# A change to a kernel

A Trainium2 kernel in raw Bass. Each change is traced through the code before it is run; then its result is given, and at the end why.

## The inputs

From the reference program:

~~~python
kernel_name = 'mk_flamingo_gated_d2_seqx_r4_6a0ac6'
~~~

The reference program's inputs, by name, type and shape:

~~~text
x: float32 [8, 512, 256]
ctx_1024: float32 [8, 512, 256]
mask_Bx1xS2_if1: int32 [8, 1, 512]
g_xattn: float32 [2]
g_ffn: float32 [2]
L0_xattn_wq: float32 [256, 256]
L0_xattn_bq: float32 [256]
L0_xattn_wk: float32 [256, 256]
L0_xattn_bk: float32 [256]
L0_xattn_wv: float32 [256, 256]
L0_xattn_bv: float32 [256]
L0_xattn_wo: float32 [256, 256]
L0_xattn_bo: float32 [256]
L0_ffn_wg: float32 [256, 8]
L0_ffn_fc1_w: float32 [8, 1024, 256]
L0_ffn_fc1_b: float32 [8, 1024]
L0_ffn_fc2_w: float32 [8, 1024, 256]
L0_ffn_fc2_b: float32 [8, 256]
L0_ffn_ln_gamma: float32 [256]
L0_ffn_ln_beta: float32 [256]
L1_xattn_q_map: float32 [256, 256]
L1_xattn_k_map: float32 [256, 256]
L1_xattn_v_map: float32 [256, 256]
L1_xattn_output_map: float32 [256, 256]
L1_ffn_weight: float32 [256, 256]
L1_ffn_bias: float32 [256]
~~~

## The kernel

This version passes the check below. Parts that the changes do not touch are left out, as marked.

~~~python
from contextlib import ExitStack
import concourse.bass as bass
from concourse import mybir
F32 = mybir.dt.float32
BF16 = mybir.dt.bfloat16
F32R = mybir.dt.float32r
I32 = mybir.dt.int32
ACT = mybir.ActivationFunctionType
ALU = mybir.AluOpType
AX = mybir.AxisListType
ds = bass.ds
P = 128
B, SEQ, D = 8, 512, 256
TPB = SEQ // P
NT = B * TPB
N = B * SEQ
KD = D // P
H, DH = 16, 16
G, HG = 4, 4
E, FF = 8, 1024
# ... lines 21 to 26 left out
TILES = CHUNK // P
# ... lines 28 to 68 left out
        self.sem, self.k = sem, 0
# ... lines 70 to 72 left out
def build(nc, a, out, stop=99):
    ctx = ExitStack()
    with ctx:
        S = Shared()
        S.nc, S.a, S.out, S.w = nc, a, out, {}
        S.sem = lambda name: ctx.enter_context(nc.semaphore(name))
        S.stage_sems, S.sems_ctx = [], ExitStack()
        def sb(name, shape, dt=F32):
            return ctx.enter_context(nc.sbuf_tensor(name, shape, dt))
# ... lines 82 to 84 left out
        S.X = sb("X", [P, NT, D])
        S.BIG = sb("BIG", [P, NT, D])
        S.ident = sb("ident", [P, P])
        S.identb = sb("identb", [P, P], BF16)
        S.onesb = sb("onesb", [P, P], BF16)
        S.triu = sb("triu", [P, P], BF16)
        S.rank8 = sb("rank8", [P, E])
        S.half = sb("half", [P, TPB])
        S.tg = sb("tg", [P, 4])
        S.w0 = sb("w0", [P, 4, KD, D])
# ... lines 95 to 98 left out
        S.w["wg"] = sb("wg", [P, KD, E])
# ... lines 100 to 103 left out
        S.b1T = sb("b1T", [P, E * KF])
        S.idx = sb("idx", [P, 2, NT])
        S.gate = sb("gate", [P, 2, NT])
        S.logit = sb("logit", [P, NT, E])
        S.slot_get = sb("slot_get", [P, SLOTS], I32)
        S.slot_put = sb("slot_put", [P, SLOTS], I32)
        S.amax = sb("amax", [P, B])
        S.wscale, S.wrscale = sb("wscale", [P, 1]), sb("wrscale", [P, 1])
        S.wquant = sb("wquant", [P, KD, D], BF16)
        S.qs = [dram(f"qs{l}", (H, 2, DH, N)) for l in range(2)]
        S.ks = [dram(f"ks{l}", (H, 2, DH, N)) for l in range(2)]
        S.key_centre = [dram(f"key_centre{l}", (8, N)) for l in range(2)]
        S.query_centre = dram("query_centre", (8, SEQ))
        S.outs = [dram(f"outs{l}", (B * G, HG, 32, SEQ)) for l in range(2)]
        S.normed = dram("normed", (N, D))
        S.ytok = dram("ytok", (E * CAP + 2 * N, D))
# ... lines 120 to 135 left out
    for sem in S.stage_sems:
        e.sem_clear(sem)
    S.stage_sems = []
# ... lines 139 to 152 left out
class Norm:
    def __init__(self, S, sb, sem, n="", sets=2):
        self.S, self.sets = S, sets
# ... lines 156 to 161 left out
    def stats(self, e, b, j, src):
        if past(b * TPB):
            e.wait_ge(self.agg, b * TPB)
        for t in range(TPB):
            e.bn_stats(self.stats6[:, t, :], src[:, t, :]).then_inc(self.stated, 1)
        if past((b + 1) * TPB):
            e.wait_ge(self.stated, (b + 1) * TPB)
        for t in range(TPB):
            e.bn_aggr(self.mv[j][:, t, :], self.stats6[:, t, :]).then_inc(self.agg, 1)
# ... lines 171 to 187 left out
        self.shifted = sem("shifted")
# ... lines 189 to 195 left out
    def activate(self, e, b, src, dst):
        j = b % 2
        e.wait_ge(self.shifted, 2 * b + 2)
        for t in range(TPB):
            e.activation(dst[:, t, :], src[:, t, :], ACT.Identity, bias=self.shift[j][:, t:t + 1],
                         scale=self.rstd[j][:, t:t + 1]).then_inc(self.normed, 1)
    def wait(self, e, b):
        if past((b + 1) * TPB):
            e.wait_ge(self.normed, (b + 1) * TPB)
# ... lines 205 to 216 left out
        self.S, self.l, self.ctx = S, l, ExitStack()
        sb = lambda name, shape, dt=F32: self.ctx.enter_context(S.nc.sbuf_tensor(f"i{l}_{name}", shape, dt))
# ... lines 219 to 225 left out
        self.room = sb("room", [P, 8, KD * SEQ])
        self.blank = S.sem(f"i{l}_blank")
        self.ld = [S.sem(f"i{l}_ld{j}") for j in range(EARLY_GROUPS)]
# ... lines 229 to 275 left out
class Ahead:
    def __init__(self, inputs, banks, sem):
        self.inputs, self.banks = inputs, banks
        self.made, self.taken, self.parted, self.turned, self.moved = (
            sem(f"ahead_{x}") for x in ("made", "taken", "parted", "turned", "moved"))
# ... lines 281 to 290 left out
    def turn(self, e):
        halves, whole = max_halves(self.inputs.nparts[0]), max_whole(self.inputs.nmax[0])
        e.wait_ge(self.taken, UNITS)
        e.tensor_copy(halves[:, :, 0, :], whole).then_inc(self.parted, 1)
        e.wait_ge(self.parted, 1)
        e.tensor_tensor(halves[:, :, 1, :], whole, halves[:, :, 0, :], ALU.subtract).then_inc(self.parted, 1)
        e.wait_ge(self.parted, 2)
        e.transpose(self.inputs.nT[0][:, :], self.inputs.nparts[0][:, :].bitcast(F32)).then_inc(self.turned, 1)
# ... lines 299 to 316 left out
        out, src = moves[m]
# ... lines 318 to 326 left out
class Projection:
    def __init__(self, sem, name, dst, full, parts, stored, steps=1):
        self.name, self.dst, self.full, self.parts, self.stored, self.steps = name, dst, full, parts, stored, steps
        self.depth = len(parts)
        self.done, self.taken, self.high, self.low = (sem(f"{x}_{name}") for x in ("done", "taken", "high", "low"))
    def cut_high(self, e, b, evictions):
        e.wait_ge(self.taken, (b + 1) * evictions)
        if b >= self.depth:
            e.wait_ge(self.stored[b % self.depth], 64 * (b // self.depth))
        e.activation(self.parts[b % self.depth][HI], self.full[:, :, :], ACT.Copy).then_inc(self.high, 1)
    def cut_low(self, e, b):
        hi, lo = self.parts[b % self.depth]
        e.wait_ge(self.high, b + 1)
        e.tensor_tensor(lo, self.full[:, :, :], hi, ALU.subtract).then_inc(self.low, 1)
# ... lines 341 to 354 left out
def project_values(e, out, w, src, which=range(TPB)):
# ... lines 356 to 367 left out
def project(S):
    nc, a = S.nc, S.a
    S.values = values = Values(S, 0)
    S.inputs = inputs = Inputs(S, 0)
    ctx, sb, ps, sem = scope(S, "p")
    with ctx:
        cT = [sb(f"cT{p}", [P, KD, SEQ], F32R) for p in ("hi", "lo")]
        hn = S.BIG[:, 2 * TPB:3 * TPB, :]
        hT = [sb(f"hT{p}", [P, KD, SEQ], F32R) for p in ("hi", "lo")]
# ... lines 377 to 384 left out
        nb = Norm(S, sb, sem)
        nb.use_shift(sb, sem)
# ... lines 387 to 389 left out
        pC, pH = ps("pC", [P, KD, SEQ]), ps("pH", [P, KD, SEQ])
        pJ = [ps(f"pJ{j}", [P, KD, SEQ]) for j in range(2)]
        ahead = Ahead(inputs, (pC, pH), sem)
        one, counted = sem("one"), sem("counted")
        S.ld_c, S.ld_x = [sem(f"first_c{j}") for j in range(2)], [sem(f"ld_x{j}") for j in range(3)]
        S.ld_m, S.ld_small = [sem(f"ld_m{j}") for j in range(2)], sem("ld_small")
# ... lines 396 to 399 left out
        ld, st = sem("ld"), sem("st")
# ... lines 401 to 420 left out
        with nc.Block() as block:
            @block.sync
            def _(e):
# ... lines 424 to 450 left out
                for b in range(B):
# ... lines 452 to 463 left out
                    if b == 1:
                        for w, src in (("wq1", "L1_xattn_q_map"), ("wk1", "L1_xattn_k_map"),
                                       ("wv1", "L1_xattn_v_map"), ("wo1", "L1_xattn_output_map"), ("wg", "L0_ffn_wg")):
                            e.dma_start(S.w[w][:, :, :], a[src].rearrange("(k p) o -> p k o", p=P)).then_inc(ld, 16)
                        for w, src in (("gamma_b", "L0_ffn_ln_gamma"), ("beta_b", "L0_ffn_ln_beta"), ("fb_b", "L1_ffn_bias")):
                            e.dma_start(S.w[w][:, :], a[src].rearrange("(o n) -> o n", o=1).broadcast_to([P, D])).then_inc(ld, 16)
# ... lines 470 to 473 left out
                e.wait_ge(ld, 16 * 8)
            @block.tensor
            def _(e):
                def turn_context(b):
                    if b > B - ROUNDS_AHEAD:
                        e.wait_ge(ahead.taken, 2 * (b - B + ROUNDS_AHEAD) - 1)
# ... lines 480 to 485 left out
                    turn(e, S, pC, context_buffer(S, b)).then_inc(turned_c, 1)
                def turn_tokens(b):
                    nb.wait(e, b)
                    if b:
                        e.wait_ge(low_h, b)
                    if b > B - ROUNDS_AHEAD:
                        e.wait_ge(ahead.taken, 2 * (b - B + ROUNDS_AHEAD))
                    turn(e, S, pH, hn).then_inc(turned_h, 1)
# ... lines 494 to 506 left out
                for b in range(B):
# ... lines 508 to 530 left out
                    e.wait_ge(k0.taken, (b + 1) * KD)
                    project_heads(e, q0_bank(b), w["q0"], hT).then_inc(q0.done, 1)
# ... lines 533 to 537 left out
                e.transpose(pb, b1raw[:, :], S.ident[0:E * KF, 0:E * KF]).then_inc(tr, 1)
# ... lines 539 to 569 left out
            def _(e):
                load_weight(e, 2, "L0_xattn_wv", ld_raw["v0"])
                load_weight(e, 0, "L0_xattn_wq", ld_raw["q0"])
                def high_weight(n, j):
                    e.wait_ge(tr, n + 1)
                    if j == "v0":
                        e.activation(w[j][HI], columns(pw[j]), ACT.Copy).then_inc(whi, 1)
                    else:
                        e.activation(dims_first(w[j][HI], True), dims_first(columns(pw[j]), False), ACT.Copy,
                                     scale=0.25 if j == "q0" else 1.0).then_inc(whi, 1)
                def high_context(b):
# ... lines 581 to 583 left out
                    e.activation(cT[HI][:, :, :], pC[:, :, :], ACT.Copy).then_inc(high_c, 1)
                def high_tokens(b):
# ... lines 586 to 588 left out
                    e.activation(hT[HI][:, :, :], pH[:, :, :], ACT.Copy).then_inc(high_h, 1)
                def normalise(b):
                    if b:
                        e.wait_ge(turned_h, b)
                    nb.activate(e, b, S.X[:, tiles(b), :], hn)
# ... lines 594 to 605 left out
                e.activation(bq4[:, :], S.w["bq"][:, :], ACT.Copy, scale=0.25).then_inc(one, 1)
                e.wait_ge(one, 1)
                normalise(0)
                for b in range(B):
# ... lines 610 to 614 left out
                    e.activation(values.of(b), by_head(as_tokens(v0_bank(b))), ACT.Copy).then_inc(v_taken, 1)
# ... lines 616 to 620 left out
                e.activation(S.tg[:, :], gl[:, :], ACT.Tanh).then_inc(ev, 1)
                e.wait_ge(tr, 5)
                e.activation(S.w["wo0"], columns(pw["o0"]), ACT.Copy).then_inc(ev, 1)
                e.activation(S.b1T[:, :], pb, ACT.Copy).then_inc(ev, 1)
# ... lines 625 to 627 left out
            def _(e):
                def mask(b):
                    e.wait_ge(S.ld_m[b % 2], 16 * (b // 2 + 1))
                    if b:
                        e.wait_ge(k0.taken, b * KD)
                    e.tensor_scalar(mb[:, :], mask_buffer(S, b), 0.0, None, ALU.not_equal).then_inc(mke, 1)
                def stats(b):
                    e.wait_ge(S.ld_x[b if b < 2 else b // 4 * 2], 16 if b < 2 else 32)
                    if b >= 2:
                        e.wait_ge(nb.shifted, 2 * b - 2)
                        nb.wait(e, b - 2)
                    nb.stats(e, b, b % 2, S.X[:, tiles(b), :])
                def low_queries(b):
                    hi, lo = q0.parts[b % 2]
                    for t in range(KD):
                        e.wait_ge(q0.high, b * KD + t + 1)
                        e.scalar_tensor_tensor(out=lo[:, t, :], in0=q0_bank(b)[:, t, :], scalar=bq4[:, t:t + 1], in1=hi[:, t, :],
                                               op0=ALU.add, op1=ALU.subtract).then_inc(q0.low, 1)
# ... lines 646 to 648 left out
                def low_tokens(b):
                    e.wait_ge(high_h, b + 1)
                    e.tensor_tensor(hT[LO][:, :, :], pH[:, :, :], hT[HI][:, :, :], ALU.subtract).then_inc(low_h, 1)
# ... lines 652 to 668 left out
                e.tensor_scalar(mf[:, 0, :], mi, 0.0, -1.0, ALU.not_equal, ALU.add).then_inc(c.up(), 1)
# ... lines 670 to 683 left out
                for b in range(B):
# ... lines 685 to 691 left out
                    for t in range(KD):
                        e.scalar_tensor_tensor(out=k0.full[:, t, :], in0=k0_bank(b)[:, t, :], scalar=S.w["bk"][:, t:t + 1],
                                               in1=mb[:, :], op0=ALU.add, op1=ALU.mult).then_inc(k0.taken, 1)
# ... lines 695 to 709 left out
                ahead.turn(e)
# ... lines 711 to 714 left out
                e.tensor_tensor(S.w["bo_b"][:, :], S.w["bo_b"][:, :], pv, ALU.add).then_inc(widened, 1)
def out_rows(S, b, g):
    r, kd = (g % 2) * HALF, g // 2
    return S.BIG[r:r + HALF, b * TPB + kd * KD:b * TPB + (kd + 1) * KD, :].rearrange("p t d -> p (t d)")
def attended(S, b, k, t):
    return S.BIG[:, b * TPB + k * KD:b * TPB + (k + 1) * KD, :].rearrange("p t d -> p (t d)")[:, t * P:(t + 1) * P]
EARLY_BATCHES = 6
SCALED_AHEAD = 3
EARLY, LATE = range(2)
class Division:
    ROWS = slice(0, EARLY_BATCHES * H), slice(EARLY_BATCHES * H, B * H)
    def __init__(self, S, l):
        self.S, self.ctx = S, ExitStack()
        sb = lambda name, shape, dt=F32: self.ctx.enter_context(S.nc.sbuf_tensor(f"d{l}_{name}", shape, dt))
# ... lines 729 to 737 left out
    def invert(self, e, part):
        batches = (EARLY_BATCHES, B - EARLY_BATCHES)[part]
        e.wait_ge(self.back[part], 2 * 16 * G * batches)
        e.reciprocal(self.rec[self.ROWS[part], :], self.den[self.ROWS[part], :]).then_inc(self.inverted, 1)
    def cut_high(self, e, part):
        e.wait_ge(self.inverted, part + 1)
        e.activation(self.parts[HI][self.ROWS[part], :], self.rec[self.ROWS[part], :], ACT.Copy).then_inc(self.high, 1)
# ... lines 745 to 747 left out
    def cut_low(self, e, part):
        rows = self.ROWS[part]
        e.wait_ge(self.high, part + 1)
        e.tensor_tensor(self.parts[LO][rows, :], self.rec[rows, :], self.parts[HI][rows, :], ALU.subtract).then_inc(self.low, 1)
    def scale(self, e, src, b, k):
        rows = self.S.BIG[:, b * TPB + k * KD:b * TPB + (k + 1) * KD, :].rearrange("p t d -> p (t d)")
        e.wait_ge(self.spread, b * KD + k + 1)
        e.tensor_tensor(rows, rows, src[:, :], ALU.mult).then_inc(self.scaled, 1)
# ... lines 756 to 767 left out
def attention(S, l):
    nc = S.nc
    S.division = division = Division(S, l)
    ctx, sb, ps, sem = scope(S, f"a{l}")
# ... lines 772 to 774 left out
    with ctx:
        inputs = S.inputs
# ... lines 777 to 779 left out
        pexp = [inputs.room[:, 2 * t:2 * t + 2, :].rearrange("p a (k t) -> p (a k) t", k=KD) for t in range(TPB)]
        nmax, nparts, nT = inputs.nmax, inputs.nparts, inputs.nT
        osb = [sb(f"osb{j}", [P, SEQ]) for j in range(2)]
        ring = ps("ring", [P, BANKS, SEQ])
        pout = ps("pout", [P, SEQ])
# ... lines 785 to 790 left out
        ld_first = inputs.ld + [sem(f"ld_first{j}") for j in range(EARLY_GROUPS, G)]
        ld = [sem(f"ld{j}", keep=True) for j in range(G)]
        mrow = [sem(f"mrow{j}") for j in range(G)]
        maxed, reduced, cut, nturned = (sem(x) for x in ("maxed", "reduced", "cut", "nturned"))
        scored, exped, summed, taken = (sem(x) for x in ("scored", "exped", "summed", "taken"))
# ... lines 796 to 807 left out
        def loaded(e, n):
            if n < G:
                e.wait_ge(ld_first[n], 16 * LOADS)
            else:
                e.wait_ge(ld[n % G], 16 * LOADS * (n // G))
        with nc.Block() as block:
            @block.sync
            def _(e):
# ... lines 816 to 821 left out
                def store_outputs(n):
                    e.wait_ge(taken, n + 1)
                    e.dma_start(S.outs[l][n, :, :, :], osb[n % 2][:, :]).then_inc(oput[n % 2], 16)
                def load_outputs(n):
                    back = division.back[EARLY if n // G < EARLY_BATCHES else LATE]
                    e.wait_ge(oput[n % 2], 16 * (n // 2 + 1))
                    e.dma_start(out_rows(S, n // G, n % G), S.outs[l][n, :, 0:DH, :]).then_inc(back, 16)
                    e.dma_start(division.den[n * HG:(n + 1) * HG, :], S.outs[l][n, :, DH, :]).then_inc(back, 16)
# ... lines 830 to 848 left out
            def _(e):
                def load(n):
                    e.wait_ge(scored, (n - G + 1) * U)
                    load_group(S, l, e, n, q[n % G], k[n % G], ld[n % G], range(LOADS))
# ... lines 853 to 855 left out
                division.make_pick(e)
                if l == 0:
                    e.tensor_scalar(S.w["bo_b"][:, :], S.w["bo_b"][:, :], S.tg[:, 0:1], None, ALU.mult).then_inc(biased, 1)
                    e.wait_ge(biased, 1)
                inputs.wait_stored(e)
                for n in range(NG):
                    if n + G < NG:
                        load(n + G)
                    if l == 0 and n % G == 1:
                        x = S.X[:, tiles(n // G), :]
                        e.tensor_tensor(x, x, over_tiles(S.w["bo_b"]), ALU.add).then_inc(added, 1)
# ... lines 867 to 870 left out
            def _(e):
# ... lines 872 to 885 left out
                def values(n, t, half):
                    b, g = n // G, n % G
                    if t == 0 and half == 0 and n:
                        e.wait_ge(taken, n)
# ... lines 890 to 897 left out
                for n in range(NG):
                    for i in range(U):
# ... lines 900 to 905 left out
                        elif s == PAIRED:
                            e.wait_ge(exped, 2 * s - 3)
                        elif s == PAIRED + 1:
# ... lines 909 to 919 left out
                        elif n and i < VALUE_LAG - 1:
# ... lines 921 to 924 left out
                for b in range(SCALED_AHEAD):
                    for kd in range(KD):
                        division.spread_rows(e, spread_bank(b, kd), b, kd)
            @block.scalar
            def _(e):
                def take_outputs(n):
# ... lines 931 to 933 left out
                    e.activation(osb[n % 2][:, :], pout[:, :], ACT.Copy).then_inc(taken, 1)
# ... lines 935 to 947 left out
            def _(e):
# ... lines 949 to 968 left out
                def quantise_weight():
# ... lines 970 to 986 left out
                    e.wait_ge(c.sem, c.k)
                    e.tensor_tensor(wa[:, :, :], wv[:, :, :], wm[:, :, :], ALU.add).then_inc(c.up(), 1)
                    e.wait_ge(c.sem, c.k)
                    e.tensor_tensor(S.wquant[:, :, :], wa[:, :, :], wm[:, :, :], ALU.subtract).then_inc(c.up(), 1)
                e.memset(pout[:, :], 0.0).then_inc(clear, 1)
                for m in range(AHEAD, NG * U):
                    reduce(m)
                    if m % U == U - 1:
                        turn_maxima(m // U)
                if l == 1:
                    quantise_weight()
                division.invert(e, EARLY)
                division.copy_high(e, EARLY)
                division.cut_low(e, EARLY)
                for b in range(SCALED_AHEAD):
                    for kd in range(KD):
                        division.scale(e, spread_bank(b, kd), b, kd)
def tiles(b):
    return ds(b * TPB, TPB)
def turn(e, S, out, src):
    for k in range(KD):
        for t in range(TPB):
            last = e.transpose(out[:, k, t * P:(t + 1) * P], src[:, t, k * P:(k + 1) * P], S.ident[:, :])
    return last
def apply_weight(e, out, srcT, w):
    for t in range(TPB):
        for k in range(KD):
            last = e.matmul(out[:, t, :], srcT[:, k, t * P:(t + 1) * P], w[:, k, :], start=(k == 0), stop=(k == KD - 1))
    return last
def over_tiles(v, n=TPB):
    return v[:, :].rearrange("p (o d) -> p o d", o=1).broadcast_to([P, n, D])
def output_product(e, S, out, b, w):
    for t in range(TPB):
        for k in range(KD):
            last = e.matmul(out[:, t, :], attended(S, b, k, t), w[:, k, :], start=(k == 0), stop=(k == KD - 1))
    return last
def route(S):
# ... lines 1024 to 1039 stand in the diff
                def spread(b, k):
                    e.wait_ge(division.scaled, b * KD + k)
                    division.spread_rows(e, pD, b, k)
                def output(b):
                    e.wait_ge(division.scaled, (b + 1) * KD)
                    if b >= 2:
                        e.wait_ge(upd, b - 1)
# ... lines 1047 to 1060 stand in the diff
                output(2)
                spread(SCALED_AHEAD, 1)
                for b in range(B):
                    if b + SCALED_AHEAD + 1 < B:
                        spread(b + SCALED_AHEAD + 1, 0)
                    turn_normed(b)
                    if b + SCALED_AHEAD < B:
# ... lines 1068 to 1088 stand in the diff
                for b in range(B):
                    e.dma_start(S.ytok[E * CAP + b * ZROWS * P:E * CAP + (b + 1) * ZROWS * P, :].rearrange("(p r) d -> p r d", p=P),
                                zeros[:, :, :]).then_inc(cleared, 16)
                for b in range(B):
                    nb.wait(e, b)
                    e.dma_start(S.normed[b * SEQ:(b + 1) * SEQ, :].rearrange("(t p) d -> p t d", p=P),
                                S.BIG[:, tiles(b), :]).then_inc(kept, 16)
                e.wait_ge(cleared, 16 * B)
                e.wait_ge(kept, 16 * B)
            @block.gpsimd
            def _(e):
                e.memset(zeros[:, :, :], 0.0).then_inc(zeroed, 1)
                for b in range(B):
# ... lines 1102 to 1129 stand in the diff
def place(S):
    nc = S.nc
    ctx, sb, ps, sem = scope(S, "l")
    QUARTERS, QT = 4, NT // 2
    sem = lambda name, keep=True: S.sem(f"l_{name}")
    S.fc = ExpertWeights(S)
    with ctx:
        S.onehot = sb("onehot", [P, 2 * E, NT], BF16)
        tot = sb("tot", [P, 2 * E, NT])
        scan = [S.w[w][:, :, :].rearrange("p k (x t) -> p (k x) t", t=NT) for w in ("wq0", "wk0")]
        loc = sb("loc", [P, 2 * E, NT])
        mine = sb("mine", [P, 2 * E, NT])
        sel, keep, at, t2, t3, c0, c1, place_of, key = (sb(x, [P, 2, NT]) for x in (
            "sel", "keep", "at", "t2", "t3", "c0", "c1", "place_of", "key"))
        count, countb, partition = sb("count", [P, P]), sb("countb", [P, P], BF16), sb("partition", [P, 1])
        unused, other = sb("unused", [P, SLOTS]), sb("other", [P, 3 * NT])
        held, lost, second, spare, token = (sb(x, [P, SLOTS]) for x in ("held", "lost", "second", "spare", "token"))
        c0_hot = [sb(f"c0_hot{j}", [P, QT, P], BF16) for j in range(2)]
        key_hot = [sb(f"key_hot{j}", [P, QT, 2, SLOTS], BF16) for j in range(2)]
        S.fc.first_raw(sb("raw_first", [P, KF, D]))
        lmax, lsum, rsum, gs, gc, gr = (sb(x, [P, NT]) for x in ("lmax", "lsum", "rsum", "gs", "gc", "gr"))
        less, ex, score, is_top, rank = (sb(x, [P, NT, E]) for x in ("less", "ex", "score", "is_top", "rank"))
        top, topr = sb("top", [P, 2, NT]), sb("topr", [P, 2, NT])
        pC, pT = ps("pC", [P, 2 * E, NT]), ps("pT", [P, 2 * E, NT])
        pS = ps("pS", [P, 2, SLOTS])
        mm, ramps, vc, exd, chosen, scaled, marked, built, slotted = (sem(x) for x in (
            "mm", "ramps", "vc", "exd", "chosen", "scaled", "marked", "built", "slotted"))
        with nc.Block() as block:
            @block.tensor
            def _(e):
                e.wait_ge(chosen, 1)
                flat = S.onehot[:, :, :].rearrange("p e t -> p (e t)")
                e.matmul(pC[:, :, :].rearrange("p e t -> p (e t)"), S.triu[:, :], flat, start=True, stop=True).then_inc(mm, 1)
                e.matmul(pT[:, :, :].rearrange("p e t -> p (e t)"), S.onesb[:, :], flat, start=True, stop=True).then_inc(mm, 1)
                for qq in range(QUARTERS):
                    S.fc.turn_fc1(e, 0, 0, qq)
                    e.wait_ge(built, qq + 1)
                    for m in range(QT):
# ... lines 1168 to 1184 left out
            def _(e):
                c = Chain(vc)
                each_expert = lambda v: v.rearrange("p (t o) -> p t o", o=1).broadcast_to([P, NT, E])
                e.tensor_reduce(lmax[:, :], S.logit[:, :, :], AX.X, ALU.max).then_inc(c.up(), 1)
                e.wait_ge(c.sem, c.k)
                e.tensor_tensor(less[:, :, :], S.logit[:, :, :], each_expert(lmax[:, :]), ALU.subtract).then_inc(c.up(), 1)
                e.wait_ge(exd, 1)
                e.tensor_reduce(lsum[:, :], ex[:, :, :], AX.X, ALU.add).then_inc(c.up(), 1)
# ... lines 1193 to 1197 left out
                for kk in range(2):
                    e.tensor_reduce(top[:, kk, :], score[:, :, :], AX.X, ALU.max).then_inc(c.up(), 1)
# ... lines 1200 to 1202 left out
                    ranks = S.rank8[:, :].rearrange("p (o x) -> p o x", o=1).broadcast_to([P, NT, E])
                    e.tensor_tensor(rank[:, :, :], is_top[:, :, :], ranks, ALU.mult).then_inc(c.up(), 1)
                    e.wait_ge(c.sem, c.k)
                    e.tensor_reduce(topr[:, kk, :], rank[:, :, :], AX.X, ALU.max).then_inc(c.up(), 1)
# ... lines 1207 to 1209 left out
                    ins = e.tensor_copy(S.onehot[:, kk * E:(kk + 1) * E, :].rearrange("p x t -> p t x"), is_top[:, :, :])
                    if kk == 0:
                        ins.then_inc(c.up(), 1)
                        e.scalar_tensor_tensor(out=score[:, :, :], in0=is_top[:, :, :], scalar=-2.0, in1=score[:, :, :],
                                                     op0=ALU.mult, op1=ALU.add).then_inc(c.up(), 1)
# ... lines 1215 to 1217 left out
                e.tensor_scalar(S.idx[:, :, :], topr[:, :, :], -1.0, float(E), ALU.mult, ALU.add).then_inc(c.up(), 1)
                e.tensor_tensor(gs[:, :], top[:, 0, :], top[:, 1, :], ALU.add).then_inc(c.up(), 1)
# ... lines 1220 to 1224 left out
                e.tensor_tensor(S.gate[:, :, :], top[:, :, :],
                                      gr[:, :].rearrange("p (o t) -> p o t", o=1).broadcast_to([P, 2, NT]), ALU.mult).then_inc(c.up(), 1)
# ... lines 1227 to 1231 left out
                for n, d in enumerate((1, 2, 4, 8, 16)):
                    dst = scan[n % 2]
                    e.tensor_tensor(dst[:, :, d:NT], src[:, :, d:NT], src[:, :, 0:NT - d], ALU.add).then_inc(c.up(), 1)
# ... lines 1235 to 1239 left out
                e.tensor_tensor(mine[:, :, :], loc[:, :, :], pC[:, :, :], ALU.add).then_inc(c.up(), 1)
                e.wait_ge(c.sem, c.k)
                e.tensor_tensor(mine[:, E:2 * E, :], mine[:, E:2 * E, :],
                                      src[:, 0:E, NT - 1:NT].broadcast_to([P, E, NT]), ALU.add).then_inc(c.up(), 1)
# ... lines 1244 to 1246 left out
                for kk in range(2):
                    e.tensor_reduce(sel[:, kk, :], loc[:, kk * E:(kk + 1) * E, :].rearrange("p x t -> p t x"), AX.X, ALU.add).then_inc(c.up(), 1)
                e.wait_ge(c.sem, c.k)
                e.tensor_scalar(at[:, :, :], sel[:, :, :], -1.0, None, ALU.add).then_inc(c.up(), 1)
                e.wait_ge(c.sem, c.k)
                e.tensor_scalar(t2[:, :, :], at[:, :, :], 1.0 / P, -(P - 1) / (2.0 * P), ALU.mult, ALU.add).then_inc(c.up(), 1)
                e.tensor_scalar(keep[:, :, :], at[:, :, :], float(CAP), None, ALU.is_lt).then_inc(c.up(), 1)
                e.wait_ge(c.sem, c.k)
                e.tensor_scalar(t3[:, :, :], t2[:, :, :], 1.5 * 2.0 ** 23, None, ALU.add).then_inc(c.up(), 1)
                e.wait_ge(c.sem, c.k)
                e.tensor_scalar(c1[:, :, :], t3[:, :, :], -1.5 * 2.0 ** 23, None, ALU.add).then_inc(c.up(), 1)
                e.wait_ge(c.sem, c.k)
                e.scalar_tensor_tensor(out=c0[:, :, :], in0=c1[:, :, :], scalar=-float(P), in1=at[:, :, :],
                                       op0=ALU.mult, op1=ALU.add).then_inc(c.up(), 1)
                e.scalar_tensor_tensor(out=place_of[:, :, :], in0=S.idx[:, :, :], scalar=float(CAP // P), in1=c1[:, :, :],
                                       op0=ALU.mult, op1=ALU.add).then_inc(c.up(), 1)
                e.wait_ge(c.sem, c.k)
                e.scalar_tensor_tensor(out=key[:, :, :], in0=place_of[:, :, :], scalar=1.0, in1=keep[:, :, :],
                                       op0=ALU.add, op1=ALU.mult).then_inc(c.up(), 1)
                e.wait_ge(ramps, 5)
                e.wait_ge(c.sem, c.k)
                for qq in range(QUARTERS):
# ... lines 1269 to 1271 left out
                    for m in range(QT):
                        t = qq % 2 * QT + m
                        e.tensor_scalar(c0_hot[j][:, m, :], countb[:, :], c0[:, kk, t:t + 1], None, ALU.is_equal).then_inc(marked, 1)
                        e.tensor_scalar(key_hot[j][:, m, 0, :], countb[:, 1:SLOTS + 1], key[:, kk, t:t + 1],
                                        float(kk * NT + t + 1), ALU.is_equal, ALU.mult).then_inc(marked, 1)
# ... lines 1277 to 1284 left out
                e.scalar_tensor_tensor(out=token[:, :], in0=held[:, :], scalar=float(P), in1=pS[:, 1, :],
                                       op0=ALU.mult, op1=ALU.add).then_inc(c.up(), 1)
                e.scalar_tensor_tensor(out=lost[:, :], in0=held[:, :], scalar=0.0, in1=other[:, 0:SLOTS],
                                       op0=ALU.is_equal, op1=ALU.mult).then_inc(c.up(), 1)
                e.tensor_scalar(second[:, :], held[:, :], float(NT), -float(N), ALU.is_gt, ALU.mult).then_inc(c.up(), 1)
# ... lines 1290 to 1292 left out
                e.tensor_tensor(lost[:, :], lost[:, :], second[:, :], ALU.add).then_inc(c.up(), 1)
                e.scalar_tensor_tensor(out=S.slot_put[:, :], in0=token[:, :], scalar=float(E * CAP - P), in1=spare[:, :],
                                       op0=ALU.add, op1=ALU.add).then_inc(c.up(), 1)
                e.wait_ge(c.sem, c.k)
                e.scalar_tensor_tensor(out=S.slot_get[:, :], in0=token[:, :], scalar=-float(P), in1=lost[:, :],
                                       op0=ALU.add, op1=ALU.add).then_inc(c.up(), 1)
            @block.gpsimd
            def _(e):
# ... lines 1301 to 1304 left out
                e.iota(unused[:, :], pattern=[[P, SLOTS]], base=P - E * CAP, channel_multiplier=1,
                       allow_small_or_imprecise_dtypes=True).then_inc(ramps, 1)
                e.iota(other[:, :], pattern=[[0, 3], [P, NT]], base=P, channel_multiplier=1,
# ... lines 1308 to 1311 left out
                for w in ("gamma_b", "beta_b"):
                    e.tensor_scalar(S.w[w][:, :], S.w[w][:, :], S.tg[:, 2:3], None, ALU.mult).then_inc(scaled, 1)
# ... lines 1314 to 1316 left out
    S.sems_ctx = ExitStack()
class ExpertWeights:
    GROUPS = 4
    def __init__(self, S):
        self.S, self.ctx = S, ExitStack()
        sb = lambda name, shape, dt=F32: self.ctx.enter_context(S.nc.sbuf_tensor(f"fc_{name}", shape, dt))
# ... lines 1323 to 1326 left out
        self.turned = self.ctx.enter_context(S.nc.psum_tensor("fc_turned", [P, 4, P], F32))
# ... lines 1328 to 1343 left out
    def turn_fc1(self, e, n, x, w):
# ... lines 1345 to 1350 left out
        for j in range(4):
            last = e.transpose(self.turned[:, j, :], self.raw_fc1(n)[:, j0 + j, k * P:(k + 1) * P], self.S.ident[:, :])
        last.then_inc(self.trw, 1)
    def take_fc1(self, e, n, x, w):
# ... lines 1355 to 1357 left out
        cut(e, self.w1T[x][HI][:, k, j0 * P:(j0 + 4) * P], self.w1T[x][LO][:, k, j0 * P:(j0 + 4) * P],
            self.turned[:, :, :], self.wte, 2 * m)
    def take_fc1_high(self, e, n, x, w):
# ... lines 1361 to 1364 left out
        e.activation(self.w1T[x][HI][:, k, j0 * P:(j0 + 4) * P], self.turned[:, :, :], ACT.Copy).then_inc(self.wte, 1)
    def take_fc1_low(self, e, n, x, w):
        m, k, j0 = n * self.GROUPS + w, w // 2, (w % 2) * 4
        e.wait_ge(self.wte, 2 * m + 1)
        e.tensor_tensor(self.w1T[x][LO][:, k, j0 * P:(j0 + 4) * P], self.turned[:, :, :],
                        self.w1T[x][HI][:, k, j0 * P:(j0 + 4) * P], ALU.subtract).then_inc(self.wte, 1)
    def cut_fc2_high(self, e, n, x, w):
# ... lines 1372 to 1376 left out
        e.activation(self.w2[x][:, at, HI, :], self.raw[:, at, :], ACT.Copy).then_inc(self.w2e, 1)
# ... lines 1378 to 1395 left out
def experts(S):
    nc, a = S.nc, S.a
    ctx, sb, ps, sem = scope(S, "e")
    with ctx:
# ... lines 1400 to 1406 left out
        pH = [ps(f"pH{j}", [P, SEQ]) for j in range(2)]
        pY = [ps(f"pY{t}", [P, 2, D]) for t in range(TILES)]
        ldb = sem("ldb")
        S.first_context = sem("first_context")
        ldr = [sem(f"ldr{j}", keep=True) for j in range(2)]
        shifted = sem("shifted")
        trr, rte, up, act, hi, lo, used, down, summed, ye = (sem(x) for x in (
            "trr", "rte", "up", "act", "hi", "lo", "used", "down", "summed", "ye"))
        S.yst = yst = sem("yst", keep=True)
        fc, WG = S.fc, S.fc.GROUPS
        w1T, w2, turned = fc.w1T, fc.w2, fc.turned
        CHUNKS, STEPS = E * NCH, E * NCH * KF
# ... lines 1419 to 1422 left out
        with nc.Block() as block:
            @block.sync
            def _(e):
                e.dma_start(b2[:, :], a["L0_ffn_fc2_b"][0:1, :].broadcast_to([P, D])).then_inc(ldb, 16)
                for n in range(1, E):
                    fc.load_fc2(e, n)
                    if n + 1 < E:
# ... lines 1430 to 1436 left out
            def _(e):
                def turn_rows(m, g):
# ... lines 1439 to 1443 left out
                    for k in range(KD):
                        for t in range(t0, t1):
                            last = e.transpose(turned[:, 2 * k + t - t0, :], rows[:, t, k * P:(k + 1) * P], S.ident[:, :])
# ... lines 1447 to 1505 left out
            def _(e):
                for s in range(STEPS):
# ... lines 1508 to 1522 left out
                    e.activation(hid[s % 3][HI][:, :], full[s % 2][:, :], ACT.Copy).then_inc(hi, 1)
            @block.vector
            def _(e):
# ... lines 1526 to 1531 left out
                def take_output(m):
                    def first(t):
                        e.wait_ge(down, m * TILES + t + 1)
                        e.tensor_tensor(y[:, t, :], pY[t][:, LO, :], b2[:, :], ALU.add).then_inc(summed, 1)
# ... lines 1536 to 1539 left out
                    for t in range(TILES):
# ... lines 1541 to 1543 left out
                        e.tensor_tensor(y[:, t, :], pY[t][:, HI, :], y[:, t, :], ALU.add).then_inc(ye, 1)
# ... lines 1545 to 1565 left out
            def _(e):
# ... lines 1567 to 1575 left out
                for m in range(CHUNKS):
                    if m < B:
                        x = S.X[:, tiles(m), :]
                        e.tensor_tensor(x, x, over_tiles(S.w["beta_b"]), ALU.add).then_inc(shifted, 1)
# ... lines 1580 to 1596 left out
def combine(S):
    nc = S.nc
    S.values = values = Values(S, 1)
    S.inputs = inputs = Inputs(S, 1)
    ctx, sb, ps, sem = scope(S, "c")
    with ctx:
# ... lines 1603 to 1606 left out
        hT = sb("hT", [P, KD, SEQ])
        nb1, nb2 = Norm(S, sb, sem, "1", 1), Norm(S, sb, sem, "2", 2)
        product, shift = ([sb(f"{x}{j}", [P, TPB]) for j in range(2)] for x in ("product", "shift"))
        shifted = sem("shifted")
# ... lines 1611 to 1613 left out
        pH, pQ = ps("pH", [P, KD, SEQ]), ps("pQ", [P, KD, SEQ])
        pC, pK = ps("pC", [P, KD, SEQ]), ps("pK", [P, KD, SEQ])
        ahead = Ahead(inputs, (pC, pK), sem)
        wq1, wk1, ordered = S.w["wv0"], S.w["wo0"], sem("ordered")
# ... lines 1618 to 1623 left out
        added, centred, upd, trh, hte = (sem(x) for x in ("added", "centred", "upd", "trh", "hte"))
        ADDS = 2 * TPB
        with nc.Block() as block:
            @block.gpsimd
            def _(e):
# ... lines 1629 to 1639 left out
                e.wait_ge(S.yst, 16 * E * NCH * TILES)
# ... lines 1641 to 1645 left out
                for i in range(B):
# ... lines 1647 to 1654 left out
                    e.tensor_tensor(product[i % 2][:, :], nb2.mv[i % 2][:, :, 0], nb2.rstd[i % 2][:, :], ALU.mult).then_inc(shifted, 1)
                    e.wait_ge(shifted, 2 * i + 1)
                    e.tensor_scalar(shift[i % 2][:, :], product[i % 2][:, :], -1.0, None, ALU.mult).then_inc(shifted, 1)
# ... lines 1658 to 1660 left out
            def _(e):
# ... lines 1662 to 1668 left out
                for b in range(B):
                    x, acc = S.X[:, tiles(b), :], S.BIG[:, tiles(b), :]
                    for kk in range(2):
                        e.wait_ge(got[b % 2][kk], 16 * (b // 2 + 1))
                        for t in range(TPB):
                            e.scalar_tensor_tensor(out=acc[:, t, :], in0=yg[b % 2][:, kk, t, :],
                                                   scalar=S.gate[:, kk, ds(b * TPB + t, 1)], in1=acc[:, t, :],
                                                   op0=ALU.mult, op1=ALU.add).then_inc(added, 1)
# ... lines 1677 to 1684 left out
                    for t in range(TPB):
                        e.scalar_tensor_tensor(out=x[:, t, :], in0=acc[:, t, :], scalar=nb1.rstd[0][:, t:t + 1], in1=x[:, t, :],
                                               op0=ALU.mult, op1=ALU.add).then_inc(upd, 1)
                    e.wait_ge(upd, (b + 1) * TPB)
# ... lines 1689 to 1702 left out
            def _(e):
                def turn_context(b):
# ... lines 1705 to 1707 left out
                    turn(e, S, pC, context).then_inc(turned_c, 1)
# ... lines 1709 to 1713 left out
                def values_of(b):
                    e.wait_ge(k1.taken, b + 1)
                    apply_weight(e, as_tokens(pK), cT[b % 2], S.w["wv1"]).then_inc(v_done, 1)
                def turn_normed(b):
                    nb2.wait(e, b)
                    if b:
                        e.wait_ge(hte, b)
                    turn(e, S, pH, hn).then_inc(trh, 1)
                def queries(b):
                    e.wait_ge(hte, b + 1)
# ... lines 1724 to 1757 left out
            def _(e):
                def take_context(b):
# ... lines 1760 to 1762 left out
                    e.activation(cT[b % 2][:, :, :], pC[:, :, :], ACT.Copy).then_inc(taken_c, 1)
                def take_keys(b):
# ... lines 1765 to 1767 left out
                    e.activation(k1.full[:, :, :], pK[:, :, :], ACT.Copy).then_inc(k1.taken, 1)
# ... lines 1769 to 1772 left out
                def normalise(b):
                    e.wait_ge(shifted, 2 * b + 2)
                    if b:
                        e.wait_ge(trh, b)
                    for t in range(TPB):
                        e.activation(hn[:, t, :], S.X[:, b * TPB + t, :], ACT.Identity, bias=shift[b % 2][:, t:t + 1],
                                     scale=nb2.rstd[b % 2][:, t:t + 1]).then_inc(nb2.normed, 1)
                def take_turned(b):
                    e.wait_ge(trh, b + 1)
                    if b:
                        e.wait_ge(q_done, b)
                    e.activation(hT[:, :, :], pH[:, :, :], ACT.Copy).then_inc(hte, 1)
# ... lines 1785 to 1834 left out
def merge(S):
    nc, division = S.nc, S.division
    ctx, sb, ps, sem = scope(S, "m")
    with ctx:
        nb = Norm(S, sb, sem)
        nb.use_shift(sb, sem)
        pY = [ps(f"pY{j}", [P, TPB, D]) for j in range(2)]
        pD = [ps(f"pD{j}", [P, SEQ]) for j in range(KD)]
        pW = ps("pW", [P, KD, D], BF16)
        yd, upd, maxed, wtr, wte = (sem(x) for x in ("yd", "upd", "maxed", "wtr", "wte"))
        with nc.Block() as block:
# ... lines 1846 to 1880 left out
            def _(e):
                def scale(b):
                    for k in range(KD):
                        division.scale(e, pD[k], b, k)
# ... lines 1885 to 1913 left out
def quantise(S):
    nc = S.nc
    ctx, sb, ps, sem = scope(S, "q")
    with ctx:
        am, scale, rscale, inv1, inv, floor = (sb(x, [P, 1]) for x in ("am", "scale", "rscale", "inv1", "inv", "floor"))
# ... lines 1919 to 1931 left out
        pY = [ps(f"pY{j}", [P, TPB, D]) for j in range(2)]
        turned, factored, oned = sem("turned"), sem("factored"), sem("oned")
        MOST, FACTOR, SCALE, LIFTED = 1, 5, 6, 17
        scaled, masked, made, added, rounded = (sem(x) for x in ("scaled", "masked", "made", "added", "rounded"))
        trv, vte, yd, fin = (sem(x) for x in ("trv", "vte", "yd", "fin"))
        st = [sem(f"st{j}") for j in range(2)]
        with nc.Block() as block:
# ... lines 1939 to 1952 left out
            def _(e):
# ... lines 1954 to 1960 left out
                def take_turned(b):
                    e.wait_ge(trv, b + 1)
                    if b >= 2:
                        e.wait_ge(yd, b - 1)
                    e.activation(vqT[b % 2][:, :, :], pV[:, :, :], ACT.Copy).then_inc(vte, 1)
# ... lines 1966 to 2091 left out
~~~

## The check

Each version is built for the chip and then run in the instruction-level simulator with its race detector on. The run must end, and the outputs must be finite and agree with the reference within bounds. A version can fail by a data race, a semaphore race, a deadlock, NaN or inf, wrong values, a read of memory that it has not written, or a refusal by the build. The simulator fills memory that was never written with NaN and refuses most reads of bytes that still belong to an earlier tile.

## Change 1, to the kernel above

~~~diff
--- before.py
+++ after.py
@@ -1024,16 +1024,25 @@
     nc, division = S.nc, S.division
     ctx, sb, ps, sem = scope(S, "r")
     with ctx:
-        hT = sb("hT", [P, KD, SEQ])
+        hT = [S.inputs.room[:, j, :].rearrange("p (k t) -> p k t", k=KD) for j in range(2)]
         nb = Norm(S, sb, sem)
         nb.use_shift(sb, sem)
         pH = ps("pH", [P, KD, SEQ])
         pY = [ps(f"pY{j}", [P, TPB, D]) for j in range(2)]
-        pL = ps("pL", [P, TPB, E])
+        pL = ps("pL", [P, NT, E])
         pD = ps("pD", [P, SEQ])
         zeros, zeroed, cleared = sb("zeros", [P, ZROWS, D]), sem("zeroed"), sem("cleared")
         kept = sem("kept")
         yd, upd, trh, hte, ld, lkept = (sem(x) for x in ("yd", "upd", "trh", "hte", "ld", "lkept"))
+        LAST_OUTPUT, ON_VECTOR = B - SCALED_AHEAD - 1, B - 2
+        def turned(b):
+            late = b - LAST_OUTPUT - 2
+            return pH if late < 0 else pY[late % 2][:, :, :].rearrange("p t d -> p (t d)").rearrange("p (k q) -> p k q", k=KD)
+        def take_turned(b, e, copy):
+            e.wait_ge(trh, b + 1)
+            if b >= 2:
+                e.wait_ge(ld, b - 1)
+            copy(hT[b % 2], turned(b)[:, :, :]).then_inc(hte, 1)
         with nc.Block() as block:
             @block.tensor
             def _(e):
@@ -1047,14 +1056,15 @@
                     output_product(e, S, pY[b % 2], b, S.w["wo0"]).then_inc(yd, 1)
                 def turn_normed(b):
                     nb.wait(e, b)
-                    if b:
-                        e.wait_ge(hte, b)
-                    turn(e, S, pH, S.BIG[:, tiles(b), :]).then_inc(trh, 1)
+                    if b <= LAST_OUTPUT + 1:
+                        if b:
+                            e.wait_ge(hte, b)
+                    else:
+                        e.wait_ge(upd, B)
+                    turn(e, S, turned(b), S.BIG[:, tiles(b), :]).then_inc(trh, 1)
                 def logits(b):
                     e.wait_ge(hte, b + 1)
-                    if b:
-                        e.wait_ge(lkept, b)
-                    apply_weight(e, pL, hT, S.w["wg"]).then_inc(ld, 1)
+                    apply_weight(e, pL[:, tiles(b), :], hT[b % 2], S.w["wg"]).then_inc(ld, 1)
                 output(0)
                 output(1)
                 spread(SCALED_AHEAD, 0)
@@ -1068,21 +1078,25 @@
                         output(b + SCALED_AHEAD)
                     if b + SCALED_AHEAD + 1 < B:
                         spread(b + SCALED_AHEAD + 1, 1)
-                    logits(b)
+                    if b <= LAST_OUTPUT:
+                        logits(b)
+                    elif b > LAST_OUTPUT + 1:
+                        logits(b - 1)
+                logits(B - 1)
             @block.scalar
             def _(e):
-                def take_turned(b):
-                    e.wait_ge(trh, b + 1)
-                    if b:
-                        e.wait_ge(ld, b)
-                    e.activation(hT[:, :, :], pH[:, :, :], ACT.Copy).then_inc(hte, 1)
-                for b in range(-1, B):
-                    if b >= 0:
-                        take_turned(b)
-                    if b + 1 < B:
-                        nb.activate(e, b + 1, S.X[:, tiles(b + 1), :], S.BIG[:, tiles(b + 1), :])
-                    if b == -1:
-                        division.cut_high(e, LATE)
+                def copy(out, src):
+                    return e.activation(out, src, ACT.Copy)
+                def normalise(b):
+                    nb.activate(e, b, S.X[:, tiles(b), :], S.BIG[:, tiles(b), :])
+                normalise(0)
+                division.cut_high(e, LATE)
+                for b in range(ON_VECTOR - 1):
+                    take_turned(b, e, copy)
+                    normalise(b + 1)
+                normalise(ON_VECTOR)
+                take_turned(ON_VECTOR - 1, e, copy)
+                normalise(B - 1)
             @block.sync
             def _(e):
                 e.wait_ge(zeroed, 1)
@@ -1102,28 +1116,28 @@
                     nb.power_and_shift(e, b)
             @block.vector
             def _(e):
-                for i in range(B + 2):
-                    if i < B:
-                        x = S.X[:, tiles(i), :]
-                        e.wait_ge(yd, i + 1)
-                        e.scalar_tensor_tensor(out=x, in0=pY[i % 2][:, :, :], scalar=S.tg[:, 0:1], in1=x,
-                                               op0=ALU.mult, op1=ALU.add).then_inc(upd, 1)
-                        if i and i + SCALED_AHEAD - 1 < B:
-                            division.scale(e, pD, i + SCALED_AHEAD - 1, 1)
-                        e.wait_ge(upd, i + 1)
-                        if i >= 2:
-                            e.wait_ge(nb.shifted, 2 * i - 2)
-                            nb.wait(e, i - 2)
-                        nb.stats(e, i, i % 2, x)
-                        if i == 0:
-                            division.invert(e, LATE)
-                        if i == 1:
-                            division.cut_low(e, LATE)
-                        if i + SCALED_AHEAD < B:
-                            division.scale(e, pD, i + SCALED_AHEAD, 0)
+                for i in range(B):
+                    x = S.X[:, tiles(i), :]
+                    e.wait_ge(yd, i + 1)
+                    e.scalar_tensor_tensor(out=x, in0=pY[i % 2][:, :, :], scalar=S.tg[:, 0:1], in1=x,
+                                           op0=ALU.mult, op1=ALU.add).then_inc(upd, 1)
+                    if i and i + SCALED_AHEAD - 1 < B:
+                        division.scale(e, pD, i + SCALED_AHEAD - 1, 1)
+                    e.wait_ge(upd, i + 1)
                     if i >= 2:
-                        e.wait_ge(ld, i - 1)
-                        e.tensor_copy(S.logit[:, tiles(i - 2), :], pL[:, :, :]).then_inc(lkept, 1)
+                        e.wait_ge(nb.shifted, 2 * i - 2)
+                        nb.wait(e, i - 2)
+                    nb.stats(e, i, i % 2, x)
+                    if i == 0:
+                        division.invert(e, LATE)
+                    if i == 1:
+                        division.cut_low(e, LATE)
+                    if i + SCALED_AHEAD < B:
+                        division.scale(e, pD, i + SCALED_AHEAD, 0)
+                for b in range(ON_VECTOR, B):
+                    take_turned(b, e, e.tensor_copy)
+                e.wait_ge(ld, B)
+                e.tensor_copy(S.logit[:, :, :], pL[:, :, :]).then_inc(lkept, 1)
     S.division.ctx.close()
     S.inputs.ctx.close()
     S.values.ctx.close()
~~~

### Trace

1. The diff in order.
- Setup: `hT` becomes two [P, KD, SEQ] views of `S.inputs.room`, slots 0 and 1. `pL` grows to [P, NT, E]. `LAST_OUTPUT`, `ON_VECTOR`, `turned` and a shared `take_turned` appear.
- Tensor: `turn_normed` writes `pH` or `pY`, waiting on `hte` or `upd`. `logits` writes `pL[:, tiles(b), :]` and loses the `lkept` wait. From b = 5 the logits lag by one.
- Scalar: takes 0 to 5 only, with `normalise(6)` ahead of take 5.
- Vector: the loop runs B trips. Takes 6 and 7 follow, then one copy of `pL` into `S.logit`. `hte` now has increments from two engines.

2. Constants. B = 8 and SCALED_AHEAD = 3, so `LAST_OUTPUT` = 4 and `ON_VECTOR` = 6. `turned(b)` is `pH` for b = 0..5, `pY[0]` for 6 and `pY[1]` for 7. The scalar order is n0, cut_high, t0 n1, t1 n2, t2 n3, t3 n4, t4 n5, n6, t5, n7. Tensor logits are 0..4 in trips 0..4, none in trip 5, 5 in trip 6, 6 in trip 7, and 7 after the loop. Each batch has one normalise and one logits on these lists.

3. Shapes and memory. `room` is F32 [P, 8, 1024], so `room[:, j, :]` split by k = 2 gives [P, 2, 512], which is what `apply_weight` indexes. `wg` is F32 too. `room` stays open until `S.inputs.ctx.close()` at the end of `route`. Its attention use as `pexp` belongs to the preceding stage. No printed line in `route` uses it otherwise. Each slot is written by a take before its first intended read.

4. PSUM. `pH` takes 4 KiB, two `pY` 8 KiB, `pL` 32 * 8 * 4 = 1024 bytes, and `pD` 2 KiB. That is 2 + 4 + 1 + 1 = 8 banks with `pL` in one bank. Does `start=(k == 0)` damage earlier logits in that bank? The Trainium skill's PSUM page says the first matmul of a group clears written-bits over the bank but not data. Each t group finishes k = 0, 1 before the next begins, so finished columns keep their values. Vector reads `pL` only after `e.wait_ge(ld, B)`, when no more matmuls follow.

5. Reuse of `pY` for 6 and 7. The last readers are vector's updates of trips 6 and 7. `e.wait_ge(upd, B)` covers both, and `output(7)` is issued in trip 4 (b + 3 = 7), whose `yd` precedes update 7. Take 6 reads `pY[0]` while turn 7 may write `pY[1]`, which is in other banks. Vector may read PSUM, and these are single PSUM inputs copied to SBUF. This place holds.

6. Is there a cycle?
- First trips: `spread(3, 0)` needs `scaled` 6; vector trip 0 does scale(3, 0), and `spread(3, 1)` needs 7. Take 0 needs `trh` 1; turn 0 needs four `normed`.
- Middle, trip 4: turn 4 needs `normed` 20 and `hte` 4. `output(7)` needs `scaled` 16 and `upd` 6, both from vector trip 5, which needs `yd` 6 from tensor trip 2. `logits(4)` needs `hte` 5, take 4, which needs `ld` 3.
- Last: turn 5 needs `normed` 24. Vector trip 7 needs `yd` 8, `shifted` 12, `normed` 24. Turn 6 needs `normed` 28 and `upd` 8. Take 5 needs `trh` 6 and `ld` 4. Take 6 needs `trh` 7 and `ld` 5. Take 7 needs `trh` 8 and `ld` 6. All are supplied by earlier work, so no deadlock.

7. `hT` slot reuse. Take b waits `ld` >= b - 1, meaning logits(b - 2) finished with slot b % 2. Take 6 waits 5 (logits 4), take 7 waits 6 (logits 5). Since `ld` is tensor-only and matmuls complete in order, the count names the batch. `pH` reuse for turns up to 5 waits `hte` >= b, with all increments that far coming from scalar.

8. The two producers of `hte`. Scalar gives increments for takes 0..5, vector for 6 and 7. The wait at stake is `logits(5)`: `e.wait_ge(hte, b + 1)`, that is 6. Can vector's take 6 supply the sixth increment before scalar's take 5?
- Take 6 waits `trh` 7 and `ld` 5.
- `trh` 7 is turn 6. It waits `nb.wait(e, 6)`, so `normalise(6)`, and `upd` 8. The new else branch drops the `hte` wait.
- `normalise(6)` stands before take 5 in the scalar stream: `normalise(ON_VECTOR)` then `take_turned(ON_VECTOR - 1, e, copy)`. Its completion says nothing of take 5.
- `ld` 5 is logits(4), which needed only `hte` 5, takes 0..4.
- Vector's own earlier waits reach `normed` 24 at most (`nb.wait(e, 5)` in trip 7), which is `normalise(5)`.
- On the tensor queue, turn 6 precedes logits(5), so logits(5)'s wait cannot hold take 6 back.
No chain leads from take 5 to take 6.

9. Consequence with numbers. `hte` stands at 5 after take 4. Scalar issues `normalise(6)` and then take 5, an ACTIVATE of 1024 elements per partition. Tensor meanwhile turns batch 6 and raises `trh` to 7; vector copies `pY[0]` and increments. If that lands first, `hte` = 6 is met by take 6, and `logits(5)` reads `hT[1]`, which take 5 is still writing and which otherwise holds batch 3. Durations may favour take 5, as it starts earlier, but nothing enforces it. The wait for 6 can be met by different increments; the underlying `hT[1]` write and read are then unordered as well.

10. Remaining waits on `hte`. `logits(6)` waits 7: it follows logits(5), but 7 needs both takes 5 and 6, since take 7 waits `ld` 6 and `trh` 8; turn 7 needs `normalise(7)`, and that activation is issued after take 5. By counting, take 7 comes only after logits(5). Only the wait for 6 is ambiguous.

11. `S.logit` is read in `place`, after `route`'s final copy. `lkept` keeps an increment with no waiter, which is harmless. The order n0..n7 is kept, so `normed` counts still name batches for the sync stores.

12. Weighing: shapes, banks and progress hold. The one fault is that `hte` receives unordered increments from scalar (take 5) and vector (take 6), with `logits(5)` waiting for the sixth. The detector should report that as a semaphore race, ahead of any numerical effect. A report as a data race on `hT[1]` is the nearest alternative.

Verdict before the run: it fails with a semaphore race (chance of passing: 12 in 100).

### Result

The version failed with a semaphore race.

~~~text
SemaphoreRace: DVE (I-7661) increments semaphore 208:r_hte from 6 to 7 and is not ordered after PE (I-7326)'s wait for it >= 6, which can be met by Activation (I-7416) (incremented it to 6) and also by this update: on hardware the wait may pass after either.
~~~

## Trying a fix

Step 8 already found this fault. PE (I-7326) is `logits(5)` waiting for `hte` 6, Activation (I-7416) is take 5, and DVE (I-7661), raising 6 to 7, is take 6. The repair tried here orders DVE's increment after Activation's sixth.

~~~diff
--- before.py
+++ after.py
@@ -1135,4 +1135,5 @@
                     if i + SCALED_AHEAD < B:
                         division.scale(e, pD, i + SCALED_AHEAD, 0)
+                e.wait_ge(hte, ON_VECTOR)
                 for b in range(ON_VECTOR, B):
                     take_turned(b, e, e.tensor_copy)
~~~

Vector now waits for `hte` 6, which only scalar's takes 0 to 5 can supply, so takes 6 and 7 increment after every counted increment. Take 5 needs `trh` 6 and `ld` 4, and `normalise(6)` needs statistics from vector's finished loop, so no cycle appears. `hT[1]` is also ordered for `logits(5)`. The remaining risk is a second fault behind this one, in left-out lines or the shared `room` views. Chance of passing: 89 in 100.

The patched version passed the check.

The run confirms that `e.wait_ge(hte, ON_VECTOR)` orders take 6 after take 5, and that no second fault shows in the simulator; the patched version was not run on a chip. It is a cure. It gives up the overlap of take 6 with take 5, which use different `hT` slots and PSUM banks. An `hte` wait of 6 before turn 6 would also order them, untried, but would hold back the transposes too.

## Why change 1 failed

The rule is the message's: a wait for a count must not be satisfiable by different unordered increments. An increment that the wait does not count is safe when it is ordered after the wait, or after the increments that the wait does count; it races only when it is ordered after neither. The patch gives take 6 the second of these orders. Before the change, scalar's `take_turned` alone raised `hte`, one take after another.

On a chip the wait may pass early and `logits(5)` may read `hT[1]` half written; the Trainium skill's architecture page says engines run in parallel, ordered only by semaphores. Not run on a chip.

The trace in hindsight. The verdict before the run was right. Step 8 decided it, step 9 followed it to the buffer, and step 10 confined the ambiguity to one wait, the one that the message names. On step 9's remark about durations, the message shows that in this simulated run Activation made `hte` 6 and DVE then raised it from 6 to 7, so take 5 landed first there; no run shows the order on a chip. The `hT[1]` overlap in step 9 has the same cause, and the patched version does not have it, because `hte` 6 there requires take 5. The passing run raised no objection to the room, banks and progress of steps 3 to 6, in the simulator only.

To carry over. When work that raises one counting semaphore is split over two engines, check for each wait that every increment it does not count is ordered after the wait, or after all the increments it counts; if one is ordered after neither, the count no longer names the buffer.
